# A change to a kernel

A Trainium2 kernel in Tile for eight cores. Each change is traced through the code before it is run; then its result is given, and at the end why.

## The inputs

From the reference program:

~~~python
kernel_name = 'mk_adj_preln_d2_adj_256_422be1'
~~~

The reference program's inputs, by name, type and shape, before any split over the cores:

~~~text
x: bfloat16 [64, 256, 256]
adj: bfloat16 [64, 256, 256]
L0_gnn_W: bfloat16 [256, 256]
L0_gnn_b: bfloat16 [256]
L1_gnn_w_se: bfloat16 [3, 256]
L1_gnn_b_se: bfloat16 [3]
L1_gnn_conv1_w: bfloat16 [256, 256, 1]
L1_gnn_bn1_g: bfloat16 [256]
L1_gnn_bn1_b: bfloat16 [256]
L1_gnn_bn1_m: bfloat16 [256]
L1_gnn_bn1_v: bfloat16 [256]
L1_gnn_conv2_w: bfloat16 [256, 256, 17]
L1_gnn_bn2_g: bfloat16 [256]
L1_gnn_bn2_b: bfloat16 [256]
L1_gnn_bn2_m: bfloat16 [256]
L1_gnn_bn2_v: bfloat16 [256]
L1_gnn_w_msg: bfloat16 [256, 256]
L1_gnn_b_msg: bfloat16 [256]
L1_gnn_w_ih: bfloat16 [768, 512]
L1_gnn_b_ih: bfloat16 [768]
L1_gnn_w_hh: bfloat16 [768, 256]
L1_gnn_b_hh: bfloat16 [768]
~~~

## The kernel

This version passes the check below.

~~~python
from contextlib import ExitStack
import concourse.bass as bass
import concourse.tile as tile
from concourse import mybir
BF = mybir.dt.bfloat16
F32 = mybir.dt.float32
ACTF = mybir.ActivationFunctionType
ALU = mybir.AluOpType
AX = mybir.AxisListType
EPS = 1e-5
C8 = ("core_a", "core_b", "hbm")
NB = 8
def input_shard_spec():
    return {
        "x": (C8, None, None),
        "adj": (C8, None, None),
        "L1_gnn_conv2_w": ("core_a", "core_b", None),
        "L1_gnn_w_ih": ("hbm", ("core_a", "core_b")),
    }
def kernel(tc, ins, outs):
    nc = tc.nc
    out = outs[0]
    x_d, adj_d = ins["x"], ins["adj"]
    groups = [list(range(8))]
    gp = nc.gpsimd
    half = nc.scalar.partition_id() % 2
    vq = nc.vector.partition_id()
    vhalf = vq % 2
    vquad = vq // 4
    with ExitStack() as ctx:
        cst = ctx.enter_context(tc.tile_pool(name="cst", bufs=1))
        wk = ctx.enter_context(tc.tile_pool(name="wk", bufs=2))
        su_ctx = ctx.enter_context(ExitStack())
        ps = ctx.enter_context(tc.tile_pool(name="ps", bufs=8, space=bass.MemoryType.PSUM))
        def bank(dt=F32):
            n = 512 if dt == F32 else 1024
            return ps.tile([128, n], dt, name="bk", tag="bk")
        su = su_ctx.enter_context(tc.tile_pool(name="su", bufs=1))
        CW = 128 * 17
        c2nat = su.tile([128, CW], BF, name="c2nat")
        x = cst.tile([128, NB, 2, 256], BF, name="x")
        adj = cst.tile([128, NB, 2, 256], BF, name="adj")
        wnat = su.tile([128, 3, 2, 256], BF, name="wnat")
        bnall = cst.tile([128, 2, 2], BF, name="bnall")
        brow = cst.tile([128, 515], BF, name="brow")
        ihnat = su.tile([128, 3, 128], BF, name="ihnat")
        hhnat = su.tile([128, 6, 256], BF, name="hhnat")
        vrow = su.tile([64, 128], BF, name="vrow")
        def load_adj(eng, p):
            sl = slice(2 * p, 2 * p + 2)
            eng.dma_start(out=adj[:, sl].rearrange("p b t m -> p b (t m)"), in_=adj_d[sl].rearrange("b (p t) m -> p b (t m)", p=128))
        def load_x(eng, p):
            sl = slice(2 * p, 2 * p + 2)
            eng.dma_start(out=x[:, sl].rearrange("p b t m -> p b (t m)"), in_=x_d[sl].rearrange("b (p t) m -> p b (t m)", p=128))
        nc.vector.memset(vrow[:], 0.0)
        nc.vector.memset(brow[:], 0.0)
        mhalf = cst.tile([128, 8], F32, name="mhalf")
        nc.vector.memset(mhalf[:], -0.5)
        sel = cst.tile([128, 2], F32, name="sel")
        nc.vector.memset(sel[:, 0:1], 1.0)
        nc.vector.memset(sel[:, 1:2], 0.0)
        ones = cst.tile([128, 128], BF, name="ones")
        nc.vector.memset(ones[:], 0.0)
        nc.vector.memset(ones[0:1, :], 1.0)
        onec = cst.tile([128, 1], BF, name="onec")
        nc.vector.memset(onec[:], 1.0)
        ident = cst.tile([128, 128], BF, name="ident")
        gp.memset(ident[:], 1.0)
        gp.affine_select(out=ident[:], in_=ident[:], compare_op=ALU.is_equal, fill=0.0,
                         base=0, pattern=[[-1, 128]], channel_multiplier=1)
        load_x(nc.sync, 0)
        load_adj(nc.scalar, 0)
        nc.sync.dma_start(out=bnall[:, 0], in_=ins["L1_gnn_bn2_g"].rearrange("(c p) -> p c", p=128))
        nc.sync.dma_start(out=bnall[:, 1], in_=ins["L1_gnn_bn2_v"].rearrange("(c p) -> p c", p=128))
        nc.scalar.dma_start(out=c2nat[:], in_=ins["L1_gnn_conv2_w"].rearrange("o i k -> o (i k)"))
        nc.sync.dma_start(out=wnat[:, 0], in_=ins["L0_gnn_W"].rearrange("(t p) f -> p t f", p=128))
        load_adj(nc.scalar, 1)
        load_x(nc.sync, 1)
        nc.sync.dma_start(out=ihnat[:], in_=ins["L1_gnn_w_ih"].rearrange("(j p) i -> p j i", p=128))
        nc.sync.dma_start(out=brow[0:1, 0:256], in_=ins["L0_gnn_b"][:].unsqueeze(0))
        nc.sync.dma_start(out=wnat[:, 1], in_=ins["L1_gnn_conv1_w"].rearrange("(t p) f o -> p t (f o)", p=128))
        nc.sync.dma_start(out=wnat[:, 2], in_=ins["L1_gnn_w_msg"].rearrange("(t p) f -> p t f", p=128))
        vec_names = ["L1_gnn_bn1_g", "L1_gnn_bn1_b", "L1_gnn_bn1_m", "L1_gnn_bn1_v",
                     "L1_gnn_bn2_g", "L1_gnn_bn2_b", "L1_gnn_bn2_m", "L1_gnn_bn2_v",
                     "L1_gnn_b_ih", "L1_gnn_b_hh", "L1_gnn_w_se"]
        voff = {}
        r = 0
        for n in vec_names:
            a = ins[n]
            k = 1
            for s in a.shape:
                k *= s
            k //= 128
            v = a[:] if len(a.shape) == 1 else a[:, :].flatten()
            nc.sync.dma_start(out=vrow[r:r + k, :], in_=v.rearrange("(k p) -> k p", p=128))
            voff[n] = r
            r += k
        nc.sync.dma_start(out=hhnat[:], in_=ins["L1_gnn_w_hh"].rearrange("(j p) i -> p j i", p=128))
        nc.sync.dma_start(out=brow[0:1, 256:512], in_=ins["L1_gnn_b_msg"][:].unsqueeze(0))
        nc.sync.dma_start(out=brow[0:1, 512:515], in_=ins["L1_gnn_b_se"][:].unsqueeze(0))
        def late_loads():
            for p in (2, 3):
                load_adj(nc.scalar, p)
                load_x(nc.scalar, p)
        c2c = su.tile([128, 9, 128], BF, name="c2c")
        sdiag = cst.tile([128, 128], BF, name="sdiag")
        GG = su.tile([128, 3, 3, 128], F32, name="GG")
        tmp = [su.tile([128, 3, 128], F32, name=f"tmp{i}") for i in range(5)]
        c2mine = [su.tile([128, 2, 3, 128], BF, name=f"c2mine{i}") for i in range(3)]
        c2all = [cst.tile([128, 8, 6 * 128], BF, name=f"c2all{i}") for i in range(3)]
        pw = cst.tile([128, 8], F32, name="pw")
        pwo = cst.tile([128, 8], F32, name="pwo")
        c2v = c2nat[:].rearrange("p (i k) -> p k i", k=17)
        bnown = cst.tile([128, 2], BF, name="bnown")
        mk = cst.tile([128, 1], F32, name="mk")
        nc.vector.tensor_copy(mk[:], sel[:, bass.ds(vhalf, 1)])
        def prep_c2a():
            nc.scalar.copy(c2c[:, 0:8], c2v[:, bass.ds(half * 9, 8)])
        def prep_c2s():
            nc.vector.tensor_copy(bnown[:], bnall[:, :, bass.ds(vquad, 1)].rearrange("p a b -> p (a b)"))
            nc.vector.tensor_scalar(pw[:, 4:5], bnown[:, 1:2], EPS, None, op0=ALU.add)
            gp.tensor_tensor(pwo[:, 4:5], pw[:, 4:5], mhalf[:, 4:5], op=ALU.pow)
        def prep_c2b():
            nc.vector.tensor_scalar(c2c[:, 8:9], c2v[:, 8:9], mk[:], None, op0=ALU.mult)
            nc.vector.tensor_mul(pwo[:, 5:6], bnown[:, 0:1], pwo[:, 4:5])
            nc.vector.tensor_scalar(sdiag[:], ident[:], pwo[:, 5:6], 1.0 / 24.0, op0=ALU.mult, op1=ALU.mult)
        def prep_c2t():
            for g in range(3):
                bk = bank()
                for j in range(3):
                    nc.tensor.matmul(bk[:, j * 128:j * 128 + 128], c2c[:, 3 * g + j], sdiag[:], start=True, stop=True)
                if g < 2:
                    nc.vector.tensor_copy(GG[:, g].rearrange("p k o -> p (k o)"), bk[:, 0:384])
                else:
                    nc.scalar.copy(GG[:, g].rearrange("p k o -> p (k o)"), bk[:, 0:384])
        def prep_c2c():
            g0, g1, g2 = GG[:, :, 0], GG[:, :, 1], GG[:, :, 2]
            e, m1, h, d1, s4 = [t[:] for t in tmp]
            V = nc.vector
            nc.scalar.activation(s4, g2, ACTF.Copy, scale=4.0)
            nc.scalar.activation(d1, g1, ACTF.Copy, scale=2.0)
            V.tensor_add(e, g0, g2)
            V.tensor_scalar(m1, g1, -4.0, None, op0=ALU.mult)
            V.tensor_scalar(e, e, -4.0, None, op0=ALU.mult)
            V.tensor_add(c2mine[0][:, 0], e, m1)
            V.tensor_sub(c2mine[0][:, 1], e, m1)
            gp.tensor_tensor(h, g0, s4, op=ALU.add)
            gp.tensor_tensor(c2mine[1][:, 0], h, d1, op=ALU.add)
            send(c2all[0], c2mine[0][:].rearrange("p k g o -> p (k g o)"))
            gp.tensor_tensor(c2mine[1][:, 1], h, d1, op=ALU.subtract)
            send(c2all[1], c2mine[1][:].rearrange("p k g o -> p (k g o)"))
        def prep_c2d():
            nc.scalar.activation(c2mine[2][:, 0], GG[:, :, 0], ACTF.Copy, scale=6.0)
            nc.scalar.activation(c2mine[2][:, 1], GG[:, :, 2], ACTF.Copy, scale=24.0)
        wT = cst.tile([128, 3, 2, 256], BF, name="wT")
        gmine = cst.tile([128, 3, 128], BF, name="gmine")
        gall = cst.tile([128, 8, 3 * 128], BF, name="gall")
        hhT = cst.tile([128, 2, 6, 128], BF, name="hhT")
        def prep_small(w):
            bk = bank(BF)
            for ic in range(2):
                for oc in range(2):
                    nc.tensor.transpose(bk[:, ic * 256 + oc * 128: ic * 256 + oc * 128 + 128],
                                        wnat[:, w, oc, ic * 128:ic * 128 + 128], ident[:])
            nc.scalar.copy(wT[:, w].rearrange("p a b -> p (a b)"), bk[:, 0:512])
        def prep_gru():
            bk = bank(BF)
            for j in range(3):
                nc.tensor.transpose(bk[:, j * 128:j * 128 + 128], ihnat[:, j], ident[:])
            nc.scalar.copy(gmine[:].rearrange("p k o -> p (k o)"), bk[:, 0:384])
        def prep_hh():
            for c in range(2):
                bk = bank(BF)
                for j in range(6):
                    nc.tensor.transpose(bk[:, j * 128:j * 128 + 128], hhnat[:, j, c * 128:c * 128 + 128], ident[:])
                nc.vector.tensor_copy(hhT[:, c].rearrange("p k o -> p (k o)"), bk[:, 0:768])
        bbc = cst.tile([128, 256], F32, name="bbc")
        def prep_bbc():
            pb = bank()
            nc.tensor.matmul(pb[:, 0:256], ones[:], brow[:, 0:256], start=True, stop=True)
            nc.scalar.copy(bbc[:], pb[:, 0:256])
        ex = {}
        def open_exchange():
            ex["stack"] = ExitStack()
            ex["cc"] = ex["stack"].enter_context(tc.collective(replica_groups=groups, shared_outs=[t[:] for t in c2all + [gall]], sems=4))
            ex["sent"] = []
        def send(dst, s):
            sem = ex["cc"].sems[len(ex["sent"])]
            ex["sent"].append((dst, sem))
            ex["cc"].remote_dma_broadcast_einops(dst[:], s, remote_sem=sem, repeat="R p f -> S p R f")
        def end_exchange():
            send(c2all[2], c2mine[2][:].rearrange("p k g o -> p (k g o)"))
            send(gall, gmine[:].rearrange("p k o -> p (k o)"))
            for dst, sem in ex["sent"]:
                ex["cc"].wait_inc(sem, 16, acquire=[dst[:]])
            ex["stack"].close()
        def c2w(g, k, ic, oc):
            slot, j = 4 * oc + 2 * ic + g // 3, 3 * (k // 2 % 2 if k < 4 else k - 4) + g % 3
            return c2all[k % 2 if k < 4 else 2][:, slot, j * 128:j * 128 + 128]
        def gw(k, gi, oc):
            j = gi * 2 + oc
            if k >= 4:
                return hhT[:, k - 4, j]
            return gall[:, 2 * k + j // 3, (j % 3) * 128:(j % 3) * 128 + 128]
        vc = cst.tile([128, 64], F32, name="vc")
        vd = cst.tile([128, 32], F32, name="vd")
        wse = cst.tile([128, 2, 3], BF, name="wse")
        BN1S, BN1B, BN2B, BR, BZ, BNI, BNH, BNH2 = 0, 2, 6, 8, 10, 12, 14, 16
        def TT(op, o, a, b):
            gp.tensor_tensor(o, a, b, op=op)
        def prep_vec():
            def V(n, i=0, k=2):
                o = voff["L1_gnn_" + n] + i
                return vc[:, o:o + k]
            bk = bank(BF)
            nc.tensor.transpose(bk[:, 0:64], vrow[:], ident[0:64, 0:64])
            nc.scalar.copy(vc[:], bk[:, 0:64])
            gp.tensor_copy(wse[:].rearrange("p c s -> p s c"), V("w_se", 0, 6).rearrange("p (s c) -> p s c", c=2))
            gp.tensor_scalar(pw[:, 0:2], V("bn1_v"), EPS, 0.0, op0=ALU.add, op1=ALU.add)
            gp.tensor_scalar(pw[:, 2:4], V("bn2_v"), EPS, 0.0, op0=ALU.add, op1=ALU.add)
        def prep_vec2():
            def V(n, i=0, k=2):
                o = voff["L1_gnn_" + n] + i
                return vc[:, o:o + k]
            gp.tensor_tensor(pwo[:, 0:4], pw[:, 0:4], mhalf[:, 0:4], op=ALU.pow)
            TT(ALU.mult, vd[:, 0:2], V("bn1_g"), pwo[:, 0:2])
            TT(ALU.mult, vd[:, 4:6], V("bn2_g"), pwo[:, 2:4])
            TT(ALU.mult, vd[:, 2:4], V("bn1_m"), vd[:, 0:2])
            TT(ALU.mult, vd[:, 6:8], V("bn2_m"), vd[:, 4:6])
            TT(ALU.subtract, vd[:, 2:4], V("bn1_b"), vd[:, 2:4])
            TT(ALU.subtract, vd[:, 6:8], V("bn2_b"), vd[:, 6:8])
            TT(ALU.add, vd[:, 8:12], V("b_ih", 0, 4), V("b_hh", 0, 4))
            gp.tensor_scalar(vd[:, 8:12], vd[:, 8:12], 0.5, 0.0, op0=ALU.mult, op1=ALU.add)
            gp.tensor_copy(vd[:, 12:14], V("b_ih", 4))
            gp.tensor_copy(vd[:, 14:16], V("b_hh", 4))
            gp.tensor_scalar(vd[:, 16:18], vd[:, 14:16], 0.5, 0.0, op0=ALU.mult, op1=ALU.add)
        hTs = [cst.tile([128, 2, 2, 2, 128], BF, name=f"hT{p}") for p in range(4)]
        ats = [cst.tile([128, 2, 2, 256], BF, name=f"at{p}") for p in range(4)]
        dscs = [cst.tile([128, 12], F32, name=f"dsc{p}") for p in range(4)]
        us = {}
        st0 = {}
        def s0t1(p):
            pa = st0[p, "pa"] = bank(BF)
            for i in range(2):
                for mc in range(2):
                    for t in range(2):
                        o = i * 512 + mc * 256 + t * 128
                        nc.tensor.transpose(pa[:, o:o + 128], adj[:, 2 * p + i, t].rearrange("p (m c) -> p c m", c=2)[:, mc], ident[:])
        def s0t2(p):
            nc.scalar.copy(ats[p][:].rearrange("p i a b -> p (i a b)"), st0.pop((p, "pa"))[:])
        def s0t3(p):
            dI = wk.tile([128, 2, 2, 128], BF, name="dI")
            st0[p, "dI"] = dI
            diag = ats[p][:].rearrange("p i a (t n) -> p i (a t) n", t=2)[:, :, 0::3]
            for i in range(2):
                gp.tensor_tensor(dI[:, i], diag[:, i], ident[:].unsqueeze(1).broadcast_to([128, 2, 128]), op=ALU.add)
        def s0t(p):
            s0t1(p)
            s0t2(p)
            if p > 0:
                s0t3(p)
        def s0d(p):
            mv = wk.tile([128, 4, 2], F32, name="mv")
            q = wk.tile([128, 8], F32, name="q")
            qo = wk.tile([128, 8], F32, name="qo")
            msk = wk.tile([128, 4], F32, name="msk")
            st0[p] = mv, qo, msk
            sts = []
            for j in range(4):
                st = wk.tile([128, 6], F32, name="st", bufs=8)
                sts.append(st)
                nc.vector.bn_stats(st[:], x[:, 2 * p + j // 2, j % 2])
            for j in range(4):
                nc.vector.bn_aggr(mv[:, j], sts[j][:])
            nc.vector.tensor_scalar(q[:, 0:4], mv[:, :, 1], EPS, None, op0=ALU.add)
            gp.tensor_tensor(qo[:, 0:4], q[:, 0:4], mhalf[:, 0:4], op=ALU.pow)
            yield
            if p < 1:
                nc.vector.tensor_reduce(msk[:], adj[:, 2 * p:2 * p + 2].rearrange("p b t m -> p (b t) m"), AX.X, ALU.add)
                deg = msk[:]
            else:
                deg = bank()[:, 0:4]
                for j in range(4):
                    for mc in range(2):
                        nc.tensor.matmul(deg[:, j:j + 1], ats[p][:, j // 2, mc, (j % 2) * 128:(j % 2) * 128 + 128], onec[:], start=(mc == 0), stop=(mc == 1))
            nc.vector.tensor_scalar(q[:, 4:8], deg, 1.0, 1e-37, op0=ALU.add, op1=ALU.max)
            nc.vector.tensor_scalar(msk[:], deg, 1.0, 0.0, op0=ALU.add, op1=ALU.is_gt)
            gp.tensor_tensor(qo[:, 4:8], q[:, 4:8], mhalf[:, 4:8], op=ALU.pow)
            yield
        def s0d_all(p):
            for _ in s0d(p):
                pass
        def s0u(p, on_dve=(), js=(0, 1, 2, 3)):
            mv, qo, msk = st0[p]
            dsc = dscs[p]
            if 0 in js:
                us[p] = wk.tile([128, 4, 256], BF, name="u")
                nc.vector.tensor_mul(dsc[:, 0:4], qo[:, 4:8], msk[:])
                nc.vector.tensor_mul(dsc[:, 4:8], dsc[:, 0:4], qo[:, 0:4])
                nc.vector.scalar_tensor_tensor(dsc[:, 8:12], mv[:, :, 0], -1.0, dsc[:, 4:8], op0=ALU.mult, op1=ALU.mult)
            u = us[p]
            for j in js:
                if j in on_dve:
                    nc.vector.tensor_scalar(u[:, j], x[:, 2 * p + j // 2, j % 2], dsc[:, 4 + j:5 + j], dsc[:, 8 + j:9 + j], op0=ALU.mult, op1=ALU.add)
                    nc.vector.tensor_scalar(u[:, j], u[:, j], 0.0, None, op0=ALU.max)
                else:
                    nc.scalar.activation(u[:, j], x[:, 2 * p + j // 2, j % 2], ACTF.Relu, bias=dsc[:, 8 + j:9 + j], scale=dsc[:, 4 + j:5 + j])
        mv2s = {}
        def s2a(p):
            u = us[p]
            for i in range(2):
                pg = bank()
                for fc in range(2):
                    if p == 0:
                        og = pg[:, fc * 256:fc * 256 + 256]
                        lw = [u[:, 2 * i + mc, fc * 128:fc * 128 + 128] for mc in range(2)]
                        nc.tensor.matmul(og, lw[0], ats[p][:, i, 0], start=True, stop=False)
                        nc.tensor.matmul(og[:, 0:128], lw[0], ident[:], start=False, stop=False)
                        nc.tensor.matmul(og[:, 128:256], lw[1], ident[:], start=False, stop=False)
                        nc.tensor.matmul(og, lw[1], ats[p][:, i, 1], start=False, stop=True)
                        continue
                    for t in range(2):
                        og = pg[:, fc * 256 + t * 128:fc * 256 + t * 128 + 128]
                        for mc in range(2):
                            r = st0[p, "dI"][:, i, t] if t == mc else ats[p][:, i, mc, t * 128:t * 128 + 128]
                            nc.tensor.matmul(og, u[:, 2 * i + mc, fc * 128:fc * 128 + 128], r, start=(mc == 0), stop=(mc == 1))
                ag = wk.tile([128, 2, 256], BF, name="ag")
                st0[p, "ag", i] = ag
                nc.scalar.copy(ag[:].rearrange("p a b -> p (a b)"), pg[:])
        def s2y(p):
            dsc = dscs[p]
            mv2 = wk.tile([128, 4, 2], F32, name="mv2")
            mv2s[p] = mv2
            r2 = wk.tile([128, 4], F32, name="r2")
            st0[p, "r2"] = r2
            q2 = wk.tile([128, 4], F32, name="q2")
            for i in range(2):
                b = 2 * p + i
                py = bank()
                w = wk.tile([128, 2, 256], BF, name="w")
                ag = st0[p, "ag", i]
                for t in range(2):
                    o = py[:, t * 256:t * 256 + 256]
                    for fc in range(2):
                        nc.tensor.matmul(o, ag[:, fc, t * 128:t * 128 + 128], wT[:, 0, fc], start=(fc == 0), stop=(fc == 1))
                for t in range(2):
                    o = py[:, t * 256:t * 256 + 256]
                    nc.vector.scalar_tensor_tensor(w[:, t], o, dsc[:, 2 * i + t:2 * i + t + 1], bbc[:], op0=ALU.mult, op1=ALU.add)
                yield
                nc.vector.scalar_tensor_tensor(x[:, b].rearrange("p t d -> p (t d)"), w[:].rearrange("p t d -> p (t d)"), 0.0,
                                               x[:, b].rearrange("p t d -> p (t d)"), op0=ALU.max, op1=ALU.add)
                sts = []
                for t in range(2):
                    st = wk.tile([128, 6], F32, name="st", bufs=8)
                    sts.append(st)
                    nc.vector.bn_stats(st[:], x[:, b, t])
                for t in range(2):
                    nc.vector.bn_aggr(mv2[:, 2 * i + t], sts[t][:])
                nc.vector.tensor_scalar(q2[:, 2 * i:2 * i + 2], mv2[:, 2 * i:2 * i + 2, 1], EPS, None, op0=ALU.add)
                gp.tensor_tensor(r2[:, 2 * i:2 * i + 2], q2[:, 2 * i:2 * i + 2], mhalf[:, 0:2], op=ALU.pow)
                yield
        def s2y_all(p):
            for _ in s2y(p):
                pass
        def s3a(p):
            mv2, r2 = mv2s[p], st0[p, "r2"]
            nm = wk.tile([128, 2], F32, name="nm")
            nc.vector.scalar_tensor_tensor(nm[:], mv2[:, 0:2, 0], -1.0, r2[:, 0:2], op0=ALU.mult, op1=ALU.mult)
            for j in range(2):
                u2 = wk.tile([128, 256], BF, name="u2", bufs=4)
                st0[p, "u2", j] = u2
                nc.scalar.activation(u2[:], x[:, 2 * p, j], ACTF.Relu, bias=nm[:, j:j + 1], scale=r2[:, j:j + 1])
        def s3u(p, js=(0, 1, 2, 3)):
            mv2, r2 = mv2s[p], st0[p, "r2"]
            for j in js:
                u2 = wk.tile([128, 256], BF, name="u2", bufs=4)
                st0[p, "u2", j] = u2
                nc.vector.tensor_scalar(u2[:], x[:, 2 * p + j // 2, j % 2], mv2[:, j, 0:1], r2[:, j:j + 1], op0=ALU.subtract, op1=ALU.mult)
        def s3t(p, i=None):
            bs = range(2) if i is None else (i,)
            n = len(bs) * 256
            pt = bank(BF)
            for jj, j in enumerate(j for b in bs for j in (2 * b, 2 * b + 1)):
                u2 = st0[p, "u2", j]
                for dc in range(2):
                    o = dc * n + jj * 128
                    nc.tensor.transpose(pt[:, o:o + 128], u2[:, dc * 128:dc * 128 + 128], ident[:])
            o = hTs[p][:] if i is None else hTs[p][:, :, i:i + 1]
            if i is None:
                nc.scalar.activation(o.rearrange("p a b t n -> p (a b t n)"), pt[:], ACTF.Relu)
            else:
                nc.scalar.activation(o.rearrange("p a b t n -> p a (b t n)"), pt[:, 0:512].rearrange("p (a n) -> p a n", a=2), ACTF.Relu)
        HW = 274
        hps = [cst.tile([128, 2, 2, HW], BF, name=f"hp{i}") for i in range(2)]
        Fs = [cst.tile([128, 4, 128], BF, name=f"F{i}") for i in range(2)]
        TAs = [cst.tile([128, 512], BF, name=f"TA{i}") for i in range(2)]
        TBs = [cst.tile([128, 512], BF, name=f"TB{i}") for i in range(2)]
        def prep_l1():
            for i in range(2):
                gp.memset(hps[i][:, :, :, 0:8], 0.0)
                gp.memset(hps[i][:, :, :, 264:HW], 0.0)
                gp.memset(Fs[i][:], 0.0)
                gp.memset(Fs[i][:, :, 11:13], 1.0)
                gp.memset(Fs[i][:, :, 64 + 9:64 + 11], -1.0)
                gp.memset(TAs[i][:], 0.0)
                gp.memset(TBs[i][:], 0.0)
        st4 = {}
        def conv1(p, on_dve=(), i=None):
            hT, hp = hTs[p], hps[p % 2]
            bs = slice(0, 2) if i is None else slice(i, i + 1)
            nb = 2 if i is None else 1
            for oc in range(2):
                b1 = bank()[:, 0:nb * 256]
                for ic in range(2):
                    nc.tensor.matmul(b1, wT[:, 1, ic, oc * 128:oc * 128 + 128], hT[:, ic, bs].rearrange("p b t n -> p (b t n)"),
                                     start=(ic == 0), stop=(ic == 1))
                o = hp[:, oc, bs, 8:264].rearrange("p b (n t) -> p b t n", t=2)
                iv = b1.rearrange("p (b t n) -> p b t n", b=nb, t=2)
                sc, bi = vd[:, BN1S + oc:BN1S + oc + 1], vd[:, BN1B + oc:BN1B + oc + 1]
                if oc in on_dve:
                    nc.vector.tensor_scalar(o, iv, sc, bi, op0=ALU.mult, op1=ALU.add)
                    nc.vector.tensor_scalar(hp[:, oc, bs, 8:264], hp[:, oc, bs, 8:264], 0.0, None, op0=ALU.max)
                else:
                    nc.scalar.activation(o, iv, ACTF.Relu, bias=bi, scale=sc)
        def c1T(p, i=None):
            hp = hps[p % 2]
            if i in (None, 0):
                st4[p, "TT"] = [wk.tile([128, 2, 2, 272], BF, name=n, bufs=1)
                                for n in ("te", "tf", "th4", "tf2", "t0", "t1_", "t2", "t3", "t4")]
            e, f, h4, f2, t0, t1, t2, t3, t4 = st4[p, "TT"]
            fl = lambda t: t[:].rearrange("p c b n -> p (c b) n") if i is None else t[:, :, i]
            h, ev, fv, f2v = fl(hp), fl(e), fl(f), fl(f2)
            out_ = lambda t: fl(t)[:, :, 0:270]
            V = nc.vector
            st4[p, "T"] = [(t1, 0), (t3, 0), (t2, 0), (t4, 0), (t0, 0), (t0, 1)]
            V.tensor_scalar(fl(h4), h[:, :, 0:272], 4.0, None, op0=ALU.mult)
            V.tensor_sub(ev, h[:, :, 2:274], fl(h4))
            V.tensor_add(out_(t1), ev[:, :, 2:272], ev[:, :, 1:271])
            V.tensor_tensor(out_(t2), ev[:, :, 2:272], ev[:, :, 1:271], op=ALU.subtract)
            V.tensor_sub(fv, h[:, :, 2:274], h[:, :, 0:272])
            V.tensor_scalar(f2v, fv, 2.0, None, op0=ALU.mult)
            V.tensor_add(out_(t3), fv[:, :, 2:272], f2v[:, :, 1:271])
            (nc.vector if i is not None else gp).tensor_tensor(out_(t4), fv[:, :, 2:272], f2v[:, :, 1:271], op=ALU.subtract)
            gp.tensor_tensor(out_(t0), ev[:, :, 2:272], ev[:, :, 0:270], op=ALU.subtract)
        def m_s(p):
            hT = hTs[p]
            def tok(dc, j):
                return hT[:, dc, j // 2, j % 2]
            pss = bank()
            for j in range(4):
                o = pss[:, j * 3:j * 3 + 3]
                for dc in range(2):
                    nc.tensor.matmul(o, tok(dc, j), wse[:, dc], start=(dc == 0), stop=False)
                nc.tensor.matmul(o, ones[:], brow[:, 512:515], start=False, stop=True)
            Fp, TA, TB = Fs[p % 2], TAs[p % 2], TBs[p % 2]
            s = wk.tile([128, 4, 3], F32, name="s")
            sq3 = wk.tile([128, 4, 3], F32, name="sq3")
            sq = wk.tile([128, 4, 1], F32, name="sq")
            nc.vector.tensor_copy(s[:], pss[:, 0:12].rearrange("p (j k) -> p j k", k=3))
            g = gp
            g.tensor_copy(Fp[:, :, 0:3], s[:])
            g.tensor_copy(Fp[:, :, 3:6], s[:])
            g.tensor_tensor(Fp[:, :, 6:9], s[:], Fp[:, :, 0:3], op=ALU.subtract)
            g.tensor_tensor(sq3[:], s[:], s[:], op=ALU.mult)
            g.tensor_tensor(sq[:], sq3[:, :, 0:1], sq3[:, :, 1:2], op=ALU.add)
            g.tensor_tensor(sq[:], sq[:], sq3[:, :, 2:3], op=ALU.add)
            g.tensor_copy(Fp[:, :, 9:10], sq[:])
            g.tensor_tensor(Fp[:, :, 10:11], sq[:], Fp[:, :, 9:10], op=ALU.subtract)
            g.tensor_tensor(Fp[:, :, 64:67], Fp[:, :, 0:3], Fp[:, :, 0:3], op=ALU.add)
            g.tensor_tensor(Fp[:, :, 67:70], Fp[:, :, 6:9], Fp[:, :, 6:9], op=ALU.add)
            g.tensor_tensor(Fp[:, :, 70:73], Fp[:, :, 0:3], Fp[:, :, 0:3], op=ALU.add)
            g.tensor_scalar(Fp[:, :, 75:77], Fp[:, :, 9:11], -1.0, 1.0, op0=ALU.mult, op1=ALU.mult)
        def m_m(p):
            hT = hTs[p]
            def tok(dc, j):
                return hT[:, dc, j // 2, j % 2]
            msg = wk.tile([128, 4, 256], BF, name="msg")
            st4[p, "msg"] = msg
            for i in range(2):
                pm = bank()
                for t in range(2):
                    o = pm[:, t * 256:t * 256 + 256]
                    for dc in range(2):
                        nc.tensor.matmul(o, tok(dc, 2 * i + t), wT[:, 2, dc], start=(dc == 0), stop=False)
                    nc.tensor.matmul(o, ones[:], brow[:, 256:512], start=False, stop=True)
                nc.scalar.activation(msg[:, 2 * i:2 * i + 2].rearrange("p a b -> p (a b)"), pm[:], ACTF.Relu)
        def m_t(p):
            Fp, TA, TB = Fs[p % 2], TAs[p % 2], TBs[p % 2]
            pf = bank(BF)
            for j in range(4):
                nc.tensor.transpose(pf[:, j * 128:j * 128 + 128], Fp[:, j], ident[:])
            nc.scalar.copy(TA[0:64, :], pf[0:64, 0:512])
            nc.scalar.copy(TB[0:64, :], pf[64:128, 0:512])
        def nd(p):
            TA, TB = TAs[p % 2], TBs[p % 2]
            As = st4[p, "A"] = []
            for i in range(2):
                pd = bank()
                for mt in range(2):
                    nc.tensor.matmul(pd[:, mt * 256:mt * 256 + 256], TA[:, i * 256 + mt * 128:i * 256 + mt * 128 + 128],
                                     TB[:, i * 256:i * 256 + 256], start=True, stop=True)
                A = wk.tile([128, 2, 256], BF, name="A")
                nc.scalar.activation(A[:].rearrange("p a b -> p (a b)"), pd[:], ACTF.Exp)
                gp.tensor_mul(A[:].rearrange("p a b -> p (a b)"), A[:].rearrange("p a b -> p (a b)"),
                                     ats[p][:, i].rearrange("p a b -> p (a b)"))
                As.append(A)
        def nx(p):
            msg, As = st4[p, "msg"], st4[p, "A"]
            xn = wk.tile([128, 2, 512], BF, name="xn")
            st4[p, "xn"] = xn
            for dc in range(2):
                pn = bank()
                for i in range(2):
                    for mt in range(2):
                        nc.tensor.matmul(pn[:, i * 256:i * 256 + 256], msg[:, 2 * i + mt, dc * 128:dc * 128 + 128], As[i][:, mt],
                                         start=(mt == 0), stop=(mt == 1))
                nc.scalar.copy(xn[:, dc], pn[:])
        class Conv2:
            def __init__(self, p, b0, nb, oc):
                self.hT, self.T = hTs[p], st4[p, "T"]
                if (p, "xc") not in st4:
                    st4[p, "xc"] = wk.tile([128, 2, 2, 2, 128], BF, name="xc")
                self.xc = st4[p, "xc"]
                self.nb, self.n, self.bs, self.oc = nb, nb * 64, slice(b0, b0 + nb), oc
            def flat(self, a):
                return a[:, self.oc, self.bs].rearrange("p b t n -> p (b t n)")
            def quad(self, a):
                return a[:, 0:4 * self.n].rearrange("p (b t m s) -> p t s b m", b=self.nb, t=2, s=2)
            def v(self, t, k):
                return t[:, k * self.n:k * self.n + self.n].rearrange("p (b m) -> p b m", b=self.nb)
            def plane(self, k, dst, first):
                for g in range(6):
                    for ic in range(2):
                        tt, off = self.T[k]
                        o0 = 3 * g + off
                        nc.tensor.matmul(dst, c2w(g, k, ic, self.oc), tt[:, ic, self.bs, o0:o0 + 253:4], start=first,
                                         stop=(k != 4 and g == 5 and ic == 1))
                        first = False
            def a(self):
                self.A = bank()
                for k in (0, 2, 1, 3):
                    self.plane(k, self.v(self.A, k), True)
            def a_out(self):
                A, n, oc, v = self.A, self.n, self.oc, self.v
                S = wk.tile([128, 256], F32, name="S")[:, 0:2 * n]
                sm = wk.tile([128, 256], F32, name="sm")[:, 0:2 * n]
                df = wk.tile([128, 256], F32, name="df")[:, 0:2 * n]
                self.cb = wk.tile([128, 512], F32, name="cb")[:, 0:4 * n]
                cv = self.quad(self.cb)
                nc.scalar.activation(S[:, 0:n], A[:, 0:n], ACTF.Identity, bias=vd[:, BN2B + oc:BN2B + oc + 1])
                nc.scalar.copy(S[:, n:2 * n], A[:, n:2 * n])
                nc.vector.tensor_add(sm, A[:, 2 * n:4 * n], S)
                nc.vector.tensor_sub(df, S, A[:, 2 * n:4 * n])
                nc.vector.tensor_add(cv[:, 0, 0], v(sm, 0), v(sm, 1))
                nc.vector.scalar_tensor_tensor(cv[:, 1, 0], v(df, 1), 2.0, v(df, 0), op0=ALU.mult, op1=ALU.add)
                nc.vector.scalar_tensor_tensor(cv[:, 0, 1], v(sm, 1), 4.0, v(sm, 0), op0=ALU.mult, op1=ALU.add)
                nc.vector.scalar_tensor_tensor(cv[:, 1, 1], v(df, 1), 8.0, v(df, 0), op0=ALU.mult, op1=ALU.add)
            def b(self):
                self.B = bank()
                nc.tensor.matmul(self.B[:, 0:4 * self.n], ident[:], self.flat(self.hT), start=True, stop=False)
                self.plane(4, self.quad(self.B)[:, 0, 0], False)
                self.plane(5, self.quad(self.B)[:, 1, 1], False)
            def b_out(self):
                y = self.flat(self.xc)
                nc.vector.tensor_add(y, self.B[:, 0:4 * self.n], self.cb)
                nc.vector.tensor_scalar(y, y, 0.0, None, op0=ALU.max)
        def gates(p, lo=0, hi=512):
            hT, xn, xc = hTs[p], st4[p, "xn"], st4[p, "xc"]
            if lo == 0:
                st4[p, "f"] = wk.tile([128, 2, 512], BF, name="f")
            f = st4[p, "f"]
            n = hi - lo
            fl = lambda a: a.rearrange("p b t n -> p (b t n)")[:, lo:hi]
            rhs = [xn[:, 0, lo:hi], xn[:, 1, lo:hi], fl(xc[:, 0]), fl(xc[:, 1]), fl(hT[:, 0]), fl(hT[:, 1])]
            kix = [2, 3, 0, 1, 4, 5]
            ends = []
            for oc in range(2):
                def gate(gi, ks, bk=None, last=True):
                    first = bk is None
                    if first:
                        bk = bank()[:, 0:n]
                    for m, k in enumerate(ks):
                        nc.tensor.matmul(bk, gw(kix[k], gi, oc), rhs[k], start=first and m == 0, stop=last and m == len(ks) - 1)
                    return bk
                rt = wk.tile([128, 512], BF, name="rt")[:, 0:n]
                zt = wk.tile([128, 512], BF, name="zt")[:, 0:n]
                nt = wk.tile([128, 512], BF, name="nt")[:, 0:n]
                t1 = wk.tile([128, 512], F32, name="t1")[:, 0:n]
                d1 = wk.tile([128, 512], BF, name="d1")[:, 0:n]
                ph = gate(2, [4, 5])
                pz = gate(1, [4, 5, 0, 1], last=False)
                pr = gate(0, [4, 5, 0, 1, 2, 3])
                nc.scalar.activation(rt, pr, ACTF.Tanh, bias=vd[:, BR + oc:BR + oc + 1], scale=0.5)
                nc.vector.tensor_scalar(rt, rt, 0.5, 0.5, op0=ALU.mult, op1=ALU.add)
                nc.vector.scalar_tensor_tensor(t1, ph, vd[:, BNH + oc:BNH + oc + 1], rt, op0=ALU.add, op1=ALU.mult)
                if ends:
                    ends.pop()()
                yield
                pi = gate(2, [0, 1, 2, 3])
                nc.vector.tensor_add(t1, pi, t1)
                nc.scalar.activation(nt, t1, ACTF.Tanh, bias=vd[:, BNI + oc:BNI + oc + 1])
                yield
                gate(1, [2, 3], pz)
                nc.scalar.activation(zt, pz, ACTF.Tanh, bias=vd[:, BZ + oc:BZ + oc + 1], scale=0.5)
                def end(oc=oc, d1=d1, nt=nt, zt=zt):
                    nc.vector.tensor_sub(d1, fl(hT[:, oc]), nt)
                    nc.vector.tensor_scalar(zt, zt, 0.5, 0.5, op0=ALU.mult, op1=ALU.add)
                    nc.vector.tensor_mul(d1, d1, zt)
                    nc.vector.tensor_add(f[:, oc, lo:hi], nt, d1)
                ends.append(end)
                if oc == 1:
                    end()
                yield
        def gates_last(p, lo, hi):
            hT, xn, xc = hTs[p], st4[p, "xn"], st4[p, "xc"]
            if lo == 0:
                st4[p, "f"] = wk.tile([128, 2, 512], BF, name="f")
            f = st4[p, "f"]
            n = hi - lo
            fl = lambda a: a.rearrange("p b t n -> p (b t n)")[:, lo:hi]
            rhs = [xn[:, 0, lo:hi], xn[:, 1, lo:hi], fl(xc[:, 0]), fl(xc[:, 1]), fl(hT[:, 0]), fl(hT[:, 1])]
            kix = [2, 3, 0, 1, 4, 5]
            def gate(gi, ks, oc, bk=None, last=True):
                first = bk is None
                if first:
                    bk = bank()[:, 0:n]
                for m, k in enumerate(ks):
                    nc.tensor.matmul(bk, gw(kix[k], gi, oc), rhs[k], start=first and m == 0, stop=last and m == len(ks) - 1)
                return bk
            T = [{k: wk.tile([128, 512], F32 if k == "t1" else BF, name=k)[:, 0:n] for k in ("rt", "zt", "nt", "t1", "d1")} for _ in range(2)]
            for oc, t in enumerate(T):
                ph = gate(2, [4, 5], oc)
                nc.scalar.activation(t["t1"], ph, ACTF.Identity, bias=vd[:, BNH2 + oc:BNH2 + oc + 1], scale=0.5)
                t["pr"] = gate(0, [4, 5, 0, 1, 2], oc, last=False)
            yield
            for oc, t in enumerate(T):
                gate(0, [3], oc, t["pr"])
                nc.scalar.activation(t["rt"], t["pr"], ACTF.Tanh, bias=vd[:, BR + oc:BR + oc + 1], scale=0.5)
            for oc, t in enumerate(T):
                nc.vector.scalar_tensor_tensor(t["t1"], t["rt"], 1.0, t["t1"], op0=ALU.add, op1=ALU.mult)
            yield
            def zgate(oc):
                t = T[oc]
                pz = gate(1, [4, 5, 0, 1, 2, 3], oc)
                nc.scalar.activation(t["zt"], pz, ACTF.Tanh, bias=vd[:, BZ + oc:BZ + oc + 1], scale=0.5)
                nc.vector.tensor_scalar(t["zt"], t["zt"], 0.5, 0.5, op0=ALU.mult, op1=ALU.add)
            def finish(oc):
                t = T[oc]
                nc.vector.tensor_mul(t["d1"], t["d1"], t["zt"])
                nc.vector.tensor_add(f[:, oc, lo:hi], t["nt"], t["d1"])
            zgate(0)
            for oc, t in enumerate(T):
                pi = gate(2, [0, 1, 2, 3], oc)
                nc.vector.tensor_add(t["t1"], pi, t["t1"])
                nc.scalar.activation(t["nt"], t["t1"], ACTF.Tanh, bias=vd[:, BNI + oc:BNI + oc + 1])
            yield
            for oc, t in enumerate(T):
                nc.vector.tensor_sub(t["d1"], fl(hT[:, oc]), t["nt"])
                if oc == 0:
                    finish(0)
            zgate(1)
            finish(1)
            yield
        outv = out.rearrange("(r i) (p t) d -> i p r (t d)", r=8, p=128)
        cur = {}
        def open_out(n):
            if "stack" in cur:
                cur["stack"].close()
            cur["stack"] = ExitStack()
            cur["bufs"] = [late.tile([128, 8 * 512], BF, name="every") for _ in range(4)]
            cur["cc"] = cur["stack"].enter_context(tc.collective(replica_groups=groups, shared_outs=[t[:] for t in cur["bufs"]], sems=n))
            cur["sems"] = list(cur["cc"].sems)
        def outp(p, i, t0=0, nt=2):
            b = 2 * p + i
            f, cc = st4[p, "f"], cur["cc"]
            w = nt * 256
            po = bank(BF)
            om = wk.tile([128, 2, 256], BF, name="om")[:, 0:nt]
            every = cur["bufs"][b % 4][:, t0 * 2048:t0 * 2048 + 8 * w].rearrange("p (r f) -> p r f", r=8)
            for t in range(nt):
                for dc in range(2):
                    o = (2 * i + t0 + t) * 128
                    nc.tensor.transpose(po[:, t * 256 + dc * 128:t * 256 + dc * 128 + 128], f[:, dc, o:o + 128], ident[:])
            nc.vector.tensor_add(om.rearrange("p t d -> p (t d)"), po[:, 0:w], x[:, b, t0:t0 + nt].rearrange("p t d -> p (t d)"))
            sem = cur["sems"].pop(0)
            cc.remote_dma_broadcast_einops(every, om.rearrange("p t d -> p (t d)"), remote_sem=sem, repeat="R p f -> S p R f")
            cc.wait_inc(sem, 16, acquire=[every])
            nc.sync.dma_start(out=outv[b][:, :, t0 * 256:t0 * 256 + w], in_=every)
        ET = mybir.EngineType
        with tc.manual_schedule(engines={ET.PE, ET.DVE, ET.Activation, ET.Pool}):
            prep_l1()
            s0t(0)
            d0 = s0d(0)
            next(d0)
            prep_c2a()
            next(d0)
            prep_c2s()
            prep_small(0)
            prep_bbc()
            s0u(0, (), (0, 1))
            prep_c2b()
            s0u(0, (2, 3), (2, 3))
            prep_c2t()
            open_exchange()
            prep_c2c()
            s2a(0)
            prep_c2d()
            y0 = s2y(0)
            next(y0)
            prep_gru()
            end_exchange()
            prep_vec()
            next(y0)
            prep_vec2()
            next(y0)
            s3a(0)
            next(y0, None)
            prep_small(1)
            s3t(0, 0)
            conv1(0, (), 0)
            d1 = s0d(1)
            next(d1)
            s3u(0, (2, 3))
            prep_small(2)
            c1T(0, 0)
            s0t1(1)
            s3t(0, 1)
            s0t2(1)
            conv1(0, (1,), 1)
            next(d1)
            m_s(0)
            late_loads()
            C0 = [[Conv2(0, b, 1, oc) for oc in range(2)] for b in range(2)]
            C0[0][0].a()
            m_m(0)
            c1T(0, 1)
            s0u(1)
            s0t3(1)
        with tc.manual_schedule(engines={ET.PE, ET.DVE, ET.Activation}):
            for p in range(4):
                q = p + 1
                def steps():
                    nxt = q < 4
                    nn = q + 1 < 4
                    d = d2 if p == 0 else s0d(q + 1) if nn else iter((0, 0))
                    if p == 0:
                        yield lambda: (s3t(q), next(d))
                        yield lambda: (conv1(q), m_s(q))
                        yield lambda: (c1T(q), m_m(q))
                        yield lambda: (m_t(q), s0u(2, (), (0, 1)))
                        yield lambda: s0u(2, (), (2, 3))
                        yield lambda: nd(q)
                    elif nxt:
                        yield lambda: (s0t(q + 1) if nn else None, s2a(q))
                        yield lambda: (outp(p - 1, 0), s2y_all(q))
                        yield lambda: (nx(p), outp(p - 1, 1))
                        yield lambda: (s3a(q), s3u(q, (2, 3)), next(d))
                        yield lambda: (s3t(q), next(d))
                        yield lambda: (conv1(q), m_s(q))
                        yield lambda: (c1T(q), m_m(q))
                        yield lambda: (m_t(q), s0u(q + 1, (), (0, 1)) if nn else None)
                        yield lambda: s0u(q + 1, (), (2, 3)) if nn else None
                        yield lambda: nd(q)
                st = steps()
                if p == 1:
                    su_ctx.close()
                    late = ctx.enter_context(tc.tile_pool(name="late", bufs=4))
                    open_out(4)
                if p == 0:
                    (c00, c01), (c10, c11) = C0
                    c01.a()
                    c10.a()
                    c00.a_out()
                    m_t(0)
                    s2a(1)
                    c01.a_out()
                    c11.a()
                    c00.b()
                    c00.b_out()
                    nd(0)
                    prep_hh()
                    c10.a_out()
                    c01.b()
                    c01.b_out()
                    s2y_all(1)
                    c10.b()
                    c10.b_out()
                    c11.a_out()
                    c11.b()
                    c11.b_out()
                    nx(0)
                    d2 = s0d(2)
                    next(d2)
                    s3a(1)
                    s3u(1, (2, 3))
                    s0t(2)
                elif p < 3:
                    for oc in range(2):
                        c = Conv2(p, 0, 2, oc)
                        c.a()
                        c.a_out()
                        next(st)()
                        c.b()
                        c.b_out()
                        next(st)()
                if p < 3:
                    for _ in gates(p):
                        next(st)()
                else:
                    open_out(6)
                    (c00, c01), (c10, c11) = [[Conv2(p, b, 1, oc) for oc in range(2)] for b in range(2)]
                    g0, g1 = gates_last(p, 0, 256), gates_last(p, 256, 512)
                    c00.a()
                    c00.b()
                    c10.a()
                    outp(p - 1, 0)
                    outp(p - 1, 1)
                    c00.a_out()
                    c00.b_out()
                    c01.a()
                    c01.b()
                    c01.a_out()
                    c01.b_out()
                    nx(p)
                    c10.b()
                    c10.a_out()
                    c10.b_out()
                    for _ in g0:
                        pass
                    c11.a()
                    c11.b()
                    c11.a_out()
                    c11.b_out()
                    outp(p, 0, 0, 1)
                    outp(p, 0, 1, 1)
                    for _ in g1:
                        pass
                    outp(p, 1, 0, 1)
                    outp(p, 1, 1, 1)
                    cur["stack"].close()
~~~

## The check

Each version is built for the chip and then run in the instruction-level simulator with its race detector on. The run must end, and the outputs must be finite and agree with the reference within bounds. A version can fail by a data race, a semaphore race, a deadlock, NaN or inf, wrong values, a read of memory that it has not written, or a refusal by the build. The simulator fills memory that was never written with NaN and refuses most reads of bytes that still belong to an earlier tile. Tile gives a tile its slot at its first write; tiles of one tag take their slots in the order in which the code first writes them, while other ready work may be reordered; a deadlock over slots is found when the kernel is built.

## Change 1, to the kernel above

~~~diff
--- before.py
+++ after.py
@@ -771,28 +771,32 @@
                     c01.a()
                     c10.a()
                     c00.a_out()
-                    m_t(0)
                     s2a(1)
                     c01.a_out()
+                    c10.a_out()
                     c11.a()
+                    y1 = s2y(1)
+                    next(y1)
+                    m_t(0)
                     c00.b()
+                    next(y1)
+                    c11.a_out()
+                    next(y1)
+                    c01.b()
+                    next(y1)
+                    nd(0)
                     c00.b_out()
-                    nd(0)
+                    c01.b_out()
+                    c10.b()
                     prep_hh()
-                    c10.a_out()
-                    c01.b()
-                    c01.b_out()
-                    s2y_all(1)
-                    c10.b()
+                    s3a(1)
+                    s3u(1, (2, 3))
+                    c11.b()
                     c10.b_out()
-                    c11.a_out()
-                    c11.b()
                     c11.b_out()
                     nx(0)
                     d2 = s0d(2)
                     next(d2)
-                    s3a(1)
-                    s3u(1, (2, 3))
                     s0t(2)
                 elif p < 3:
                     for oc in range(2):
~~~

### Trace

1. The diff is one hunk, in the `p == 0` branch.
 - `m_t(0)` moves after `c11.a()` and the first `next(y1)`: one PSUM bank `pf`, writes of `TAs[0]`, `TBs[0]`.
 - `c10.a_out()` moves up to directly after `c01.a_out()`: tags `S`, `sm`, `df`, `cb`, and bank A of c10.
 - `s2y_all(1)` becomes `y1 = s2y(1)` with four `next(y1)` spread out: tags `w`, `mv2`, `r2`, `q2`, `st`, banks `py`.
 - `c11.a_out()` moves before `c01.b()`; `c00.b_out()` moves after `nd(0)`; `c01.b_out()`, `c10.b()`, `prep_hh()` shift.
 - `s3a(1)` and `s3u(1, (2, 3))` move up, before `c11.b()`: tags `nm`, `u2`.
 No shape or index changes, and no semaphore is written by hand.

2. Do four `next(y1)` finish `s2y(1)`? The loop `for i in range(2)` has two `yield`s per trip, so four stops. The first stop follows the `w` writes for i=0, the second follows `r2[:, 0:2]`, the third follows `w` for i=1, the fourth follows `r2[:, 2:4]`. Nothing stands after the last `yield`, so all work is traced. `py` for i=1 is written in the third call. `s2a(1)`, which stores `st0[1, "ag", i]`, comes before the first call. This closes.

3. Does `s3a(1)` see its inputs? It reads `mv2s[1]` and `st0[1, "r2"]`, both complete after the fourth `next(y1)`, which precedes it. `u2` has `bufs=4`; its earlier four tiles were read by `s3t(0, 0)` and `s3t(0, 1)` in the preceding block, so slots come free without later work.

4. Does `nd(0)` still follow `m_t(0)`? `m_t(0)` writes `TA[0:64, :]` and `TB[0:64, :]` from Fs[0], set by `m_s(0)` in the preceding block; `nd(0)` comes five calls after the bank's copies. `nx(0)` needs the `A` tiles and is later. In order.

5. PSUM: `ps` has `bufs=8` under one tag. A00, A01, A10 are open at the start; `c00.a_out()` frees A00. `s2a(1)` opens two `pg`, each freed by its own `nc.scalar.copy`. `c01.a_out()` and `c10.a_out()` would free two more, then A11 opens, then `py` and `pf`, each read within its own call, then B00. B00 stays open past `py`, A11, B01 and the two `pd`. At most about five are held by later readers at once, so banks do not run out if the DVE keeps moving.

6. Does the DVE keep moving? The tile to check is `self.cb = wk.tile([128, 512], F32, name="cb")[:, 0:4 * n]`. It carries no `bufs`, so pool `wk` gives two slots under `bufs=2`. Its first write is `nc.vector.tensor_add(cv[:, 0, 0], v(sm, 0), v(sm, 1))` in `a_out`. Its last read is `nc.vector.tensor_add(y, self.B[:, 0:4 * self.n], self.cb)` in `b_out`. So a slot is held from `a_out` to the same object's `b_out`.

7. Before the change: c00 takes slot 0, c01 takes slot 1, `c00.b_out()` frees slot 0, `c10.a_out()` takes it, `c01.b_out()` frees slot 1, `c11.a_out()` takes it. Never more than two live.

8. After the change: `c00.a_out()` takes slot 0. `c01.a_out()` takes slot 1. `c10.a_out()` writes a third `cb`, with both slots held. The release needs c00's `b_out` or c01's `b_out`, which come after `nd(0)`. `c11.a_out()`, also ahead of `c00.b_out()`, asks for a fourth.

9. Could the scheduler move `c00.b_out()` forward? The code stands in `tc.manual_schedule(engines={ET.PE, ET.DVE, ET.Activation})`, so the DVE keeps the written order. Both the blocked write and the freeing read are DVE instructions, the write first. The c10 write waits for a read queued behind itself. Could another object's use of the tag help? The only other `cb` tiles belong to later p. The cycle does not depend on timing.

10. Are `S`, `sm`, `df` a second case? All three are read for the last time inside the same `a_out`, so they recycle. `xc` is one tile for p=0, shared by the four objects. Neither adds a fault.

11. Weighing: the reordered data flow of `s2y`, `s3a`, `m_t` and `nd` holds together, and the banks suffice. The third live `cb` in two slots is certain on every schedule and is met while the kernel is built, before any simulation. The forecast is a slot deadlock at `c10.a_out()`.

Verdict before the run: it deadlocks (chance of passing: 3 in 100).

### Result

The version deadlocked.

~~~text
concourse.bass_interp.DeadlockException: Deadlock detected!
Tile cb_780 (needed by I-785, InstTensorTensor from kernel.py::554) is waiting for a slot of tag 'cb' (without tag= or offset=, a tile's tag is its name) of pool 'wk' (bufs=2); all of that tag's slots are held by cb_734, cb_768.
Tile bk_1014 (needed by I-1015, InstMatmult from kernel.py::560) is waiting for a slot of tag 'bk' (without tag= or offset=, a tile's tag is its name) of pool 'ps' (bufs=8); all of that tag's slots are held by bk_789, bk_841, bk_856, bk_903, bk_911, bk_962, bk_988, bk_996.
If the tiles on a line above must be live at the same time, raise bufs= for their tag or give some of them another tag.
Core 0, ins I-786, InstTensorScalarPtr from kernel.py::555 deadlocked waiting for instruction I-785, InstTensorTensor from kernel.py::554 to start in instruction I-786
Core 0, ins I-787, InstTensorScalarPtr from kernel.py::556 deadlocked waiting for instruction I-786, InstTensorScalarPtr from kernel.py::555 to start in instruction I-787
Core 0, ins I-788, InstTensorScalarPtr from kernel.py::557 deadlocked waiting for instruction I-787, InstTensorScalarPtr from kernel.py::556 to start in instruction I-788
Core 0, ins I-847, InstTensorScalarPtr from kernel.py::348 deadlocked waiting for instruction I-788, InstTensorScalarPtr from kernel.py::557 to start in instruction I-847
Core 0, ins I-848, InstTensorScalarPtr from kernel.py::348 deadlocked waiting for instruction I-847, InstTensorScalarPtr from kernel.py::348 to start in instruction I-848
Core 0, ins I-882, InstTensorScalarPtr from kernel.py::350 deadlocked waiting for instruction I-847, InstTensorScalarPtr from kernel.py::348 to complete in instruction I-882
Core 0, ins I-882, InstTensorScalarPtr from kernel.py::350 deadlocked waiting for instruction I-848, InstTensorScalarPtr from kernel.py::348 to complete in instruction I-882
[cut]
~~~

## Trying a fix

Steps 6 to 9 found it: cb_734 (c00) and cb_768 (c01) fill both slots, and I-785 is c10's first write of cb_780. c11's cb also precedes c00.b_out(), so four slots keep the new order. The bk line follows from the halted DVE.

~~~diff
--- before.py
+++ after.py
@@ -546,5 +546,5 @@
                 sm = wk.tile([128, 256], F32, name="sm")[:, 0:2 * n]
                 df = wk.tile([128, 256], F32, name="df")[:, 0:2 * n]
-                self.cb = wk.tile([128, 512], F32, name="cb")[:, 0:4 * n]
+                self.cb = wk.tile([128, 512], F32, name="cb", bufs=4)[:, 0:4 * n]
                 cv = self.quad(self.cb)
                 nc.scalar.activation(S[:, 0:n], A[:, 0:n], ACTF.Identity, bias=vd[:, BN2B + oc:BN2B + oc + 1])
~~~

Four slots cover c00, c01, c10 and c11, so no cb write waits for a later b_out; the DVE can then read the eight listed banks before c11.b(). Two more 2 KiB slots cost 4 KiB per partition. With cst near 97000 bytes, wk near 80100 and late at 32768, the total is about 209900 of about 212800 bytes. That narrow margin is the main risk; the moved data flow itself stays in order. Chance of passing: 86 in 100.

The patched version passed the check.

The run confirms the `cb` cause and that the space suffices, not the byte total; the patched version was not run on a chip. The patch cures the fault and keeps the new order, for 4 KiB more per partition. Earlier `b_out` calls would also free slots, at the cost of part of the change. "read the eight listed banks before c11.b()" is false: c10's B bank, likely among them, is read by `c10.b_out()`, after `c11.b()`.

## Why change 1 failed

A slot stays held until its tile's last reader, and in `tc.manual_schedule` the DVE keeps its written order, so a write that waits for a read queued behind it never starts. The message shows both at work: `cb_734` and `cb_768` hold the slots that I-785 needs, and I-786, I-787, I-788 and I-847 each wait for the DVE instruction before them to start. Before the change, `c00.b_out()` ran ahead of `c10.a_out()`, and `c01.b_out()` and `c10.b_out()` ahead of `c11.a_out()`, so two slots sufficed.

On a chip. The build stops while the instructions are being ordered, so no program exists and nothing reaches a chip.

The trace in hindsight. Steps 6 to 9 decided it: the slot's lifetime, the third live `cb` and the fixed DVE order.

Step 4 is false in "`nd(0)` comes five calls after the bank's copies": six calls stand between them, namely `c00.b()`, `next(y1)`, `c11.a_out()`, `next(y1)`, `c01.b()` and `next(y1)`, so `nd(0)` is the seventh. The order it argues for still holds.

Step 5's bank count was conditional on the DVE moving. The message's full `bk` tag arose with the DVE stuck; the patched version leaves `ps` at eight and passes, so that line was no second fault. The pass also bears out what steps 2 to 4 conclude about the moved data flow.

To carry over. When a reordering moves a producer such as `a_out` ahead of the consumers such as `b_out` in a manual schedule, count the tiles of each tag live between first write and last read against `bufs`, and check whether the releasing read is behind the waiting write, either on the same engine or through a chain of waits over other engines.
